# A change to a kernel

A Trainium2 kernel in raw Bass. Each change is traced through the code before it is run; then its result is given, and at the end why.

## The inputs

From the reference program:

~~~python
kernel_name = 'mk_prb_d2_jaxref_r8_fa9b73'
~~~

The reference program's inputs, by name, type and shape:

~~~text
L0_attn_x: float32 [4, 1024, 128]
L0_attn_Wqkv: float32 [128, 384]
L0_attn_bqkv: float32 [384]
L0_attn_Wout: float32 [128, 128]
L0_attn_bout: float32 [128]
L0_ffn_wqkv: float32 [24, 128]
L0_ffn_w1: float32 [8, 704, 128]
L0_ffn_w2: float32 [8, 128, 352]
L1_attn_W_in: float32 [128, 512]
L1_attn_conv_k: float32 [4, 128, 256]
L1_attn_conv_b: float32 [256]
L1_attn_W_x: float32 [256, 96]
L1_attn_W_dt: float32 [64, 256]
L1_attn_b_dt: float32 [256]
L1_attn_A_log: float32 [256, 16]
L1_attn_D: float32 [256]
L1_attn_W_out: float32 [256, 128]
L1_ffn_w_gate: float32 [352, 128]
L1_ffn_w_up: float32 [352, 128]
L1_ffn_w_down: float32 [128, 352]
~~~

## The kernel

This version passes the check below. Parts that the changes do not touch are left out, as marked.

~~~python
from contextlib import ExitStack
import numpy as np
import concourse.bass as bass
from concourse import mybir
F32 = mybir.dt.float32
BF16 = mybir.dt.bfloat16
I32 = mybir.dt.int32
U32 = mybir.dt.uint32
ALU = mybir.AluOpType
ACT = mybir.ActivationFunctionType
AX = mybir.AxisListType
P = 128
B, N = 4, 1024
TILES = N // P
HALF = N // 2
HEADS, DH = 16, 8
BAND = 64
NPAD = N + 2 * BAND
SETS = 4
HPS = HEADS // SETS
EXPERTS, F = 8, 352
CH = [(0, 128), (128, 128), (256, 96)]
DI, NST, DTR, TAPS = 256, 16, 64, 4
BLK = 16
NEG = -1.0e30
R_VALID = 9 * DH
R_MAX = R_VALID + 1
K_QK = R_VALID + 1
K_ALL = R_MAX + 3
def program(nc, x, Wqkv, bqkv, Wout, bout, wr, w1, w2, W_in, conv_k, conv_b, W_x, W_dt, b_dt, A_log, Dp, W_out,
            w_gate, w_up, w_down, out):
    parts_d = nc.dram_tensor("parts_d", [2, 3, P, N], BF16, kind="Internal").ap()
    maxp_d = nc.dram_tensor("maxp_d", [3 * HPS, N], BF16, kind="Internal").ap()
    b_d = nc.dram_tensor("b_d", [NST, N], F32, kind="Internal").ap()
    with ExitStack() as ctx:
        def sb(name, shape, dt=F32, where=ctx):
            return where.enter_context(nc.sbuf_tensor(name, shape, dt))
# ... lines 38 to 41 left out
        wqkv_s = sb("wqkv_s", [P, 3 * P])
# ... lines 43 to 46 left out
        wdx_s = sb("wdx_s", [P, 2, DI])
        wbc_in = sb("wbc_in", [P, 2, 3, 2 * NST])
        wo2_s = sb("wo2_s", [P, 2, P])
        wguT = sb("wguT", [P, 2 * F])
        wdT = sb("wdT", [P, 3, P])
        sel = sb("sel", [96, 2 * NST], BF16)
        ident = sb("ident", [P, P])
        identb = sb("identb", [P, P], BF16)
        minus = sb("minus", [P, P], BF16)
        minus_bc = sb("minus_bc", [96, 2, 96], BF16)
# ... lines 57 to 62 stand in the diff
        bo_b = sb("bo_b", [P, P])
        cb_s = sb("cb_s", [P, 2])
        bdt_s = sb("bdt_s", [P, 2])
        D_s = sb("D_s", [P, 2])
        A_s = sb("A_s", [P, 2, NST])
        iota8 = sb("iota8", [P, EXPERTS])
        eps_s = sb("eps_s", [P, 1])
        one_s = sb("one_s", [P, 1])
        x0 = sb("x0", [P, TILES, P])
        x1 = sb("x1", [P, TILES, P])
        xq = sb("xq", [P, TILES, P])
# ... lines 74 to 80 stand in the diff
        delta = sb("delta", [P, 2, N])
        du = sb("du", [P, 2, N])
        bcp = sb("bcp", [96, N], BF16)
        carry = sb("carry", [P, 2, NST])
        x_in = sb("x_in", [P, TILES, P])
        xn0 = sb("xn0", [P, TILES, P])
        stats = sb("stats", [P, TILES, 6])
        mv = [sb(f"mv{k}", [P, TILES, 2]) for k in range(2)]
        std = [sb(f"std{k}", [P, TILES]) for k in range(2)]
        rstd = [sb(f"rstd{k}", [P, TILES]) for k in range(2)]
# ... lines 91 to 99 left out
        with ExitStack() as sec:
            pt = [sb(f"pt{i}", [P, HPS, 2, P], F32, sec) for i in range(2)]
            negmax = sb("negmax", [P, TILES, HPS], F32, sec)
            nmr = sb("nmr", [P, TILES, HPS], F32, sec)
            nmp = sb("nmp", [P, TILES, 3, HPS], BF16, sec)
            nmT = sb("nmT", [3 * HPS, N], BF16, sec)
            turned = sb("turned", [P, HALF], F32, sec)
            rden = sb("rden", [P, HALF // 32], F32, sec)
            att = sb("att", [P, SETS, N], F32, sec)
# ... lines 109 to 116 left out
        with ExitStack() as sec:
            xn1 = sb("xn1", [P, TILES, P], F32, sec)
            xnT1 = sb("xnT1", [P, TAPS - 1 + N], F32, sec)
            bc = sb("bc", [96, N], F32, sec)
            bch = [sb(f"bch{i}", [96, N], BF16, sec) for i in range(2)]
            tqx = sb("tqx", [P, N], F32, sec)
            part = [sb(f"part{a}", [P, 3, N], BF16, sec) for a in range(2)]
# ... lines 124 to 151 left out
        ps = ctx.enter_context(nc.psum_tensor("ps", [P, 8, 512], F32))
        def bank(i, n=1):
            return ps[:, i:i + n, :].rearrange("p a b -> p (a b)")
        S = {name: sem(name) for name in SIGNALS}
# ... lines 156 to 160 left out
        def settle(eng):
            eng.sem_inc(S["settled"], 1)
        def barrier(eng, k):
            eng.sem_inc(S["section"], 1)
            eng.wait_ge(S["section"], 5 * k)
            settle(eng)
        def sections(eng, M, T, C):
# ... lines 168 to 183 left out
                M(j + 2, j + 1)
                barrier(eng, 9 + 3 * j)
            T(B - 1, B - 2, None)
            barrier(eng, 3 * B + 1)
            C(None, B - 1)
            barrier(eng, 3 * B + 2)
            M(None, B - 1)
            barrier(eng, 3 * B + 3)
            T(None, B - 1, None)
# ... lines 193 to 198 stand in the diff
            return y[g][:, :] if tb == 0 else du[:, g, 0:HALF]
        late_h = [xn0[:, 4 * g:4 * g + 4, :].rearrange("p i d -> p (i d)") for g in range(2)]
        def late_product(b0, n_, g):
            if n_ % 2 == 0:
                return delta[:, g, 0:HALF]
            if b0 is None:
                return pt[1][:, 2 * g:2 * g + 2, :, :].rearrange("p h j q -> p (h j q)")
            return xq[:, 4 * g:4 * g + 4, :].rearrange("p i d -> p (i d)")
        def late_output(n_, g):
# ... lines 208 to 227 left out
        def rounding(dve, chain, v, t):
            chain(dve.tensor_scalar(t.bitcast(I32), v.bitcast(I32), 0x7F800000, None, ALU.bitwise_and))
            chain(dve.tensor_scalar(t, t, 1.0, 1.5 * 2.0 ** 22, ALU.max, ALU.mult))
            chain(dve.scalar_tensor_tensor(out=v, in0=v, scalar=1.0 - 2.0 ** -24, in1=t, op0=ALU.mult, op1=ALU.add))
        def quantise(dve, chain, src, v, t, am, ri, n, least):
# ... lines 233 to 235 left out
            chain(dve.tensor_tensor(v3, src3, ri.unsqueeze(2).broadcast_to([P, n, BLK]), ALU.mult))
            rounding(dve, chain, v, t)
            chain(dve.tensor_tensor(v, v, t, ALU.subtract))
            chain(dve.tensor_tensor(v3, v3, am.unsqueeze(2).broadcast_to([P, n, BLK]), ALU.mult))
        @block.sync
        def _(sp):
# ... lines 242 to 244 left out
            def edge_rows():
                sp.wait_ge(S["rowset"], 3)
                sp.wait_ge(S["pad"], 2)
                for s in range(2):
                    k3 = ks[s]
                    sp.dma_start(qs[s][R_VALID:R_VALID + 1, :, :], ones_row[0:1, 0:N].unsqueeze(1).broadcast_to([1, HPS, N])).then_inc(S["rowdma"], 16)
                    sp.dma_start(k3[R_VALID:R_VALID + 1, :, :], rows[0:1, :].unsqueeze(1).broadcast_to([1, HPS, NPAD])).then_inc(S["rowdma"], 16)
                    for j in range(3):
                        sp.dma_start(k3[R_MAX + j:R_MAX + j + 1, :, :], ones_row[0:1, :].unsqueeze(1).broadcast_to([1, HPS, NPAD])).then_inc(S["rowdma"], 16)
# ... lines 254 to 266 left out
            def stack(a, s):
                for j in range(3):
                    src = parts_d[a, j, s * HPS * DH:(s + 1) * HPS * DH, :].rearrange("(h c) t -> c h t", c=DH)
                    for r in range(3):
                        row = (j * 3 + r if a == 0 else r * 3 + j) * DH
                        dst = qs[s % 2][row:row + DH, :, :] if a == 0 else ks[s % 2][row:row + DH, :, BAND:BAND + N]
                        sp.dma_start(dst, src).then_inc(S["stack_in"], 16)
            def load_b(b1, t, dst):
                tb, n_ = divmod(t, NST)
                w = b1 * 2 + tb
                for g in range(2):
                    sp.wait_ge(*product_made(w, n_ - RING, g))
                    settle(sp)
                sp.dma_start(dst, b_d[n_:n_ + 1, tb * HALF:(tb + 1) * HALF].broadcast_to([P, HALF]))\
# ... lines 281 to 286 left out
            def heads_out(b0):
                for a in range(2):
                    sp.wait_ge(S["hi_r"], b0 * 2 + a + 1)
                    settle(sp)
                    sp.wait_ge(S["mid_r"], b0 * 2 + a + 1)
                    settle(sp)
                    sp.wait_ge(S["lo_r"], b0 * 2 + a + 1)
                    settle(sp)
                    sp.dma_start(parts_d[a].rearrange("j p n -> p j n"), part[a][:, :, :]).then_inc(S["part_out"], 16)
                sp.wait_ge(S["part_out"], b0 * 32 + 32)
                settle(sp)
            def store_b(b1):
                sp.wait_ge(S["bc_r"], b1 * 2 + 1)
                settle(sp)
                sp.dma_start(b_d, bc[0:NST, :]).then_inc(S["b_out"], 16)
                sp.wait_ge(S["b_out"], b1 * 16 + 16)
                settle(sp)
                for t in range(RING):
                    load_b(b1, t, bs[t % RING][:, :])
            def M(b0, b1):
# ... lines 307 to 313 left out
                if b0 is not None:
                    sp.wait_ge(S["stack_in"], b0 * 16 * 72 + 16 * 36)
                    settle(sp)
            def T(b0, b1, ahead):
# ... lines 318 to 322 left out
                for s in range(SETS):
                    if b0 is not None:
                        v = b0 * SETS + s
                        sp.wait_ge(S["nmT_r"], nth("nmT_r", v))
                        settle(sp)
                        sp.dma_start(maxp_d, nmT[:, :]).then_inc(S["mp_out"], 16)
                        sp.wait_ge(S["mp_out"], v * 16 + 16 + 1)
                        settle(sp)
                        sp.dma_start(qs[s % 2][R_MAX:R_MAX + 3, :, :], maxp_d.rearrange("(j h) n -> j h n", j=3)).then_inc(S["mp_in"], 16)
                        sp.wait_ge(S["mp_in"], v * 16 + 16)
                        settle(sp)
                        if s == 1:
                            for s2 in range(2, 4):
                                sp.wait_ge(S["pv_p"], nth("pv_p", (b0 * SETS + s2 - 2) * TILES + TILES - 1))
                                settle(sp)
# ... lines 338 to 340 left out
                                settle(sp)
                            if b1 is not None:
                                sp.wait_ge(S["hqT_p"], nth("hqT_p", b1 * TILES + TILES - 1))
                                settle(sp)
                                for t in range(EARLY + 2, 2 * NST):
                                    load_b(b1, t, late_b(b0, t))
                if b1 is not None:
                    sp.wait_ge(S["fin_r"], b1 + 1)
                    settle(sp)
                    dst = out[b1:b1 + 1, :, :] if isinstance(b1, int) else out[bass.ds(b1, 1), :, :]
                    sp.dma_start(dst.rearrange("o (i p) d -> p (o i) d", p=P), x1[:, :, :]).then_inc(S["o_out"], 16)
                    if b0 is None:
                        sp.wait_ge(S["o_out"], b1 * 16 + 16)
                        settle(sp)
            sections(sp, M, T, C)
        @block.gpsimd
        def _(pool):
            n = 0
            def c(ins):
                nonlocal n
                n += 1
                ins.then_inc(S["cst"], 1)
                pool.wait_ge(S["cst"], n)
            c(pool.memset(ident[:, :], 0.0))
            c(pool.affine_select(out=ident[:, :], in_=ident[:, :], compare_op=ALU.not_equal, fill=1.0, base=0,
                                 pattern=[[-1, P]], channel_multiplier=1))
            c(pool.tensor_copy(identb[:, :], ident[:, :]))
            c(pool.memset(minus[:, :], 0.0))
            c(pool.affine_select(out=minus[:, :], in_=minus[:, :], compare_op=ALU.not_equal, fill=-1.0, base=0,
                                 pattern=[[-1, P]], channel_multiplier=1))
# ... lines 371 to 373 left out
                    c(pool.tensor_copy(minus_bc[r:r + 32, j, r:r + 32], minus[r:r + 32, r:r + 32]))
            c(pool.memset(mask_q[:, :], 0.0))
            c(pool.affine_select(out=mask_q[:, :], in_=mask_q[:, :], compare_op=ALU.is_ge, fill=NEG, base=0,
                                 pattern=[[1, 2 * P]], channel_multiplier=-1))
            c(pool.affine_select(out=mask_q[:, :], in_=mask_q[:, :], compare_op=ALU.is_ge, fill=NEG, base=2 * BAND,
                                 pattern=[[-1, 2 * P]], channel_multiplier=1))
            for r in (0, BAND):
                c(pool.tensor_copy(mask_h[r:r + BAND, :], mask_q[r:r + BAND, r:r + 3 * BAND]))
            c(pool.memset(mask_k[:, :], 0.0))
            c(pool.affine_select(out=mask_k[:, 0:P], in_=mask_k[:, 0:P], compare_op=ALU.is_ge, fill=NEG, base=0,
# ... lines 384 to 389 stand in the diff
            c(pool.iota(iota8[:, :], pattern=[[1, EXPERTS]], base=0, channel_multiplier=0, allow_small_or_imprecise_dtypes=True))
            c(pool.memset(sel[:, :], 0.0))
            for j in range(3):
                c(pool.affine_select(out=sel[:, :], in_=sel[:, :], compare_op=ALU.not_equal, fill=1.0, base=-32 * j,
                                     pattern=[[-1, 2 * NST]], channel_multiplier=1))
# ... lines 395 to 400 stand in the diff
            pool.memset(rows[:, :], 0.0).then_inc(S["rowset"], 1)
            pool.memset(ones_row[:, :], 1.0).then_inc(S["rowset"], 1)
            pool.wait_ge(S["rowset"], 2)
            pool.memset(rows[:, 0:BAND], NEG)
            pool.memset(rows[:, BAND + N:NPAD], NEG).then_inc(S["rowset"], 1)
            for name, k in CREDIT.items():
                pool.sem_inc(S[name], k)
            def add(b0, b1, t, g):
                tb, n_ = divmod(t, NST)
                if b0 is None:
# ... lines 411 to 413 left out
                if n_ == 0:
                    pool.wait_ge(S["ud_r"], w * 2 + g + 1)
                else:
                    pool.wait_ge(S["y_r"], nth("y_r", 2 * (w * NST + n_ - 1) + g))
                o = sum_of(tb, g)
                pool.tensor_tensor(o, o, hc[g][n_ % 2][:, :] if t < EARLY else late_output(n_, g), ALU.add).then_inc(S["y_r"], 1)
                if n_ == NST - 1:
                    pool.wait_ge(S["y_r"], nth("y_r", 2 * (w * NST + n_) + g))
                    pool.tensor_tensor(u[:, g, tb * HALF:(tb + 1) * HALF], o, sres[:, g, tb * HALF:(tb + 1) * HALF], ALU.mult).then_inc(S["yg_r"], 1)
            def make(b0, b1, t, g):
                tb, n_ = divmod(t, NST)
                w = b1 * 2 + tb
                pool.wait_ge(S["b_in"][n_ % RING], 16 * (w * (NST // RING) + n_ // RING + 1))
                pool.wait_ge(S["h_s"], nth("h_s", 2 * (w * NST + n_ - 2) + g))
# ... lines 428 to 433 stand in the diff
                        settle(pool)
                    pool.tensor_copy(x1[:, :, :], x0[:, :, :]).then_inc(S["x1_r"], 1)
                    pool.wait_ge(S["x1_r"], b1 + 1)
                    pool.wait_ge(S["u_r"], b1 * 4 + 2)
                    settle(pool)
                    pool.wait_ge(S["dl_r"], b1 * 2 + 1)
                    pool.tensor_tensor(du[:, :, 0:HALF], delta[:, :, 0:HALF], u[:, :, 0:HALF], ALU.mult).then_inc(S["du0_r"], 1)
                    pool.wait_ge(S["du0_r"], b1 + 1)
                    for g in range(2):
                        make(b0, b1, 0, g)
            def M(b0, b1):
                if b1 is None:
                    return
                for t in range(EARLY):
                    for g in range(2):
                        if t:
                            add(b0, b1, t - 1, g)
                        if t + 1 < EARLY:
                            make(b0, b1, t + 1, g)
                for g in range(2):
                    add(b0, b1, EARLY - 1, g)
# ... lines 455 to 457 left out
            def T(b0, b1, ahead):
# ... lines 459 to 463 left out
                def each(v):
                    return v.unsqueeze(2).broadcast_to([P, 2 * F // BLK, BLK])
# ... lines 466 to 479 left out
                if b0 is not None:
# ... lines 481 to 484 left out
                    both(add, EARLY)
                    back(0)
                    back(1)
                    both(add, EARLY + 1)
# ... lines 489 to 492 left out
                    for t in range(EARLY + 2, 2 * NST):
                        for g in range(2):
                            add(b0, b1, t, g)
# ... lines 496 to 508 left out
        def _(act):
# ... lines 510 to 519 left out
            for dst, src in (
                (wqkv_s[:, :], Wqkv), (win_x[:, :], W_in[:, 0:DI]), (wg_s[:, :], W_in[:, DI:2 * DI]), (conv_s[:, :, :], conv_k.rearrange("t i o -> i t o")),
# ... lines 522 to 524 left out
                (bv_b[:, :], bqkv[2 * P:3 * P].unsqueeze(0).broadcast_to([P, P])),
                (bo_b[:, :], bout.unsqueeze(0).broadcast_to([P, P])),
# ... lines 527 to 532 left out
            act.wait_ge(S["cst"], N_CST)
            for h in range(HPS):
                act.dma_start(wout_s[32 * h:32 * h + DH, :, :], Wout.rearrange("(s h c) n -> h c s n", h=HPS, c=DH)[h]).then_inc(S["w_in"], 16)
# ... lines 536 to 566 left out
            act.activation(A_s[:, :, :], al_s[:, :, :], ACT.Exp).then_inc(S["a_neg"], 1)
# ... lines 568 to 581 left out
            def C(b0, b1):
# ... lines 583 to 589 left out
                def dt_exp(h):
                    act.wait_ge(S["z_r"], b1 * 4 + 2 * h + 2)
                    act.activation(delta[:, :, h * HALF:(h + 1) * HALF], delta[:, :, h * HALF:(h + 1) * HALF], ACT.Exp).then_inc(S["ex_r"], 1)
# ... lines 593 to 602 left out
                if b0 is not None:
                    for h in range(2):
                        act.wait_ge(S["xnT_p"], b0 * 2 + h + 1)
                        act.copy(xnT[:, BAND + h * HALF:BAND + (h + 1) * HALF], bank(h)).then_inc(S["xnT_r"], 1)
# ... lines 607 to 614 left out
                if b0 is not None:
                    head_part(0, 1)
                    act.wait_ge(S["rexp_i"], b0 + 1)
                    act.activation(pr[:, :, :, :], pr[:, :, :, :], ACT.Exp).then_inc(S["rexp_o"], 1)
# ... lines 619 to 636 left out
                if b0 is not None:
                    act.wait_ge(S["two_i"], b0 + 1)
                    act.activation(pw[0][:, :], pw[0][:, :], ACT.Exp).then_inc(S["two_o"], 1)
# ... lines 640 to 651 left out
            def M(b0, b1):
                def decay(t, g):
# ... lines 654 to 658 left out
                    act.activation(decay_bank(g), delta[:, g, tb * HALF:(tb + 1) * HALF], ACT.Exp,
                                   scale=A_s[:, g, n_:n_ + 1]).then_inc(S["dA_r"], 1)
# ... lines 661 to 665 left out
                def through(tb):
                    for g in range(2):
                        if tb:
                            act.wait_ge(*product_made(b1 * 2, NST - 1, g))
                        act.mul(sum_of(tb, g), u[:, g, tb * HALF:(tb + 1) * HALF], D_s[:, g:g + 1]).then_inc(S["ud_r"], 1)
# ... lines 671 to 681 left out
                        keep(t, 1)
                        if t == NST - 1 and b0 is not None and b1 is not None:
                            through(1)
            def T(b0, b1, ahead):
                def minus_max(s):
                    v = b0 * SETS + s
                    act.wait_ge(S["nmT_p"], nth("nmT_p", v))
                    act.wait_ge(S["mp_out"], v * 16 + 1)
                    act.copy(nmT[:, :], bank(5).bitcast(BF16)[0:3 * HPS, :]).then_inc(S["nmT_r"], 1)
                def probs(s, i, par):
# ... lines 692 to 698 stand in the diff
                    n_ = t % NST
                    w = (b1 * 2 + 1) * NST + n_
                    act.wait_ge(S["h_s"], nth("h_s", 2 * w + g - 1))
                    act.activation(late_banks(b0)[0], delta[:, g, HALF:N], ACT.Exp, scale=A_s[:, g, n_:n_ + 1]).then_inc(S["dA_r"], 1)
                def first_pass(s):
                    if b1 is None:
                        return
                    for i in range(TILES):
                        j, f = i % 2, b1 * TILES + i
                        if b0 is None and s == 0 and i < 6:
                            late_decay(EARLY + i // 2, i % 2)
                        if s == 0:
# ... lines 711 to 715 left out
                            act.activation(tg[j][:, :], bank((6, 4)[j])[:, 0:F], ACT.Tanh, scale=0.5).then_inc(S["tg_r"], 1)
# ... lines 717 to 759 left out
        def _(pe):
            pe.wait_ge(S["cst"], N_CST)
# ... lines 762 to 805 left out
            def up(b0, k, gate):
# ... lines 807 to 815 left out
                pe.matmul(bank((2, 6)[k % 2] if gate else k % 2)[0:m, :], w1T[:, k // 3, gate * F + f0:gate * F + f0 + m],
                          xnT[:, BAND + tb * HALF:BAND + (tb + 1) * HALF], start=True, stop=True).then_inc(S["g_p" if gate else "a_p"], 1)
            def C(b0, b1):
# ... lines 819 to 839 left out
                def bc_less(j):
                    pe.wait_ge(S["bh_r"], b1 * 2 + j + 1)
                    for h in range(2):
                        t = pe.matmul(bank(h)[0:96, :], minus_bc[:, j, :], bch[j][:, h * HALF:(h + 1) * HALF],
                                      start=False, stop=True, skip_group_check=True)
                    t.then_inc(S["bc_p"], 1)
                def to_heads(a):
                    for h in range(2):
                        t = pe.matmul(bank(6 + h), wqkv_s[:, a * P:(a + 1) * P], xnT[:, BAND + h * HALF:BAND + (h + 1) * HALF],
                                      start=True, stop=True)
                    t.then_inc(S["qk_p"], 1)
                def heads_less(a, j):
                    pe.wait_ge(S[("hi_r", "mid_r")[j]], b0 * 2 + a + 1)
                    for h in range(2):
                        t = pe.matmul(bank(6 + h), minus[:, :], part[a][:, j, h * HALF:(h + 1) * HALF], start=False, stop=True, skip_group_check=True)
                    t.then_inc(S["qk_m"], 1)
                if b0 is not None:
                    turn(0, b0, "xnT_p")
                    pe.wait_ge(S["xnT_r"], b0 * 2 + 2)
# ... lines 859 to 868 stand in the diff
                    turn(1, b1, "xnT1_p")
                if b0 is not None:
# ... lines 871 to 877 stand in the diff
                    conv(0, 0)
                if b0 is not None:
                    heads_less(0, 1)
                if b1 is not None:
                    conv(1, 0)
                if b0 is not None:
                    pe.wait_ge(S["lo_r"], b0 * 2 + 1)
                    to_heads(1)
                if b1 is not None:
                    pe.wait_ge(S["xnT1_r"], b1 * 2 + 2)
                    conv(0, 1)
                if b0 is not None:
# ... lines 890 to 896 stand in the diff
                if b1 is not None:
                    conv(1, 1)
                    dt(1)
                    b_and_c()
                    pe.wait_ge(S["z_r"], b1 * 4 + 2)
                    gates(0)
                    bc_less(0)
                    if b0 is not None:
                        pe.wait_ge(S["lo_r"], b0 * 2 + 2)
                    gates(1)
# ... lines 907 to 910 left out
            def spread_c(b1, t, o):
# ... lines 912 to 914 left out
                pe.matmul(o, sel[:, NST + n_:NST + n_ + 1].broadcast_to([96, P]),
                          bcp[:, tb * HALF:(tb + 1) * HALF], start=True, stop=True).then_inc(S["cc_p"], 1)
            def add(b0, b1, t):
# ... lines 918 to 925 left out
            def M(b0, b1):
# ... lines 927 to 940 left out
                for e in range(2 * EXPERTS):
                    ts = steps(e) if b1 is not None else ()
                    up(b0, 3 * e, 1)
                    if len(ts) > 0:
                        spread_c(b1, ts[0], bank(4))
                        add(b0, b1, ts[0] - 1)
# ... lines 947 to 951 left out
                    if len(ts) > 1:
                        spread_c(b1, ts[1], bank(4))
                        add(b0, b1, ts[1] - 1)
# ... lines 955 to 960 left out
                if b1 is not None:
                    add(b0, b1, EARLY - 1)
                    if b0 is None:
                        pe.wait_ge(S["y_r"], nth("y_r", 2 * (b1 * 2 * NST + EARLY) - 1))
                for s in range(4):
                    down(2 * EXPERTS - 1, s)
            def T(b0, b1, ahead):
                def scores_q(s, i):
                    if b0 is None:
                        return
                    pe.wait_ge(S["max_r"], nth("max_r", (b0 * SETS + s) * TILES + i - 2))
                    for h in range(HPS):
# ... lines 973 to 979 stand in the diff
                                      skip_group_check=True)
                    t.then_inc(S["s1_p"], 1)
                def gate_turn(i):
                    f = b1 * TILES + i
                    pe.wait_ge(S["xqT_r"], nth("xqT_r", f - 2))
                    pe.transpose(bank(5)[:, (i % 2) * P:(i % 2 + 1) * P], xq[:, i, :], ident[:, :]).then_inc(S["xqT_p"], 1)
                def gate(i):
                    f = b1 * TILES + i
                    pe.wait_ge(S["xqT_r"], nth("xqT_r", f))
# ... lines 989 to 1013 left out
                def late_down():
# ... lines 1015 to 1020 left out
                    t.then_inc(S["ld_p"], 1)
                def first_pass(s):
                    if s >= 2 and b0 is not None:
                        pe.wait_ge(S["stack_in"], b0 * 16 * 72 + 16 * 18 * (s + 1))
                        pe.wait_ge(S["p_r"], nth("p_r", (b0 * SETS + 1) * TILES + TILES - 1))
# ... lines 1026 to 1030 left out
                    for i in range(TILES):
# ... lines 1032 to 1039 left out
                        if b0 is None and i % 2 == 0:
                            spread_c(b1, EARLY + i // 2, late_banks(b0)[1])
                            if i:
                                add(b0, b1, EARLY + i // 2 - 1)
# ... lines 1044 to 1047 left out
                def turn_max(s):
# ... lines 1049 to 1053 left out
                        pe.wait_ge(S[name], nth(name, b1 * TILES + TILES - 1))
                    pe.wait_ge(S["nmT_r"], nth("nmT_r", v - 1))
                    pe.wait_ge(S["nm_lo"], v + 1)
                    for i in range(TILES):
                        t = pe.transpose(bank(5).bitcast(BF16)[0:3 * HPS, i * P:(i + 1) * P],
                                         nmp[:, i, :, :].rearrange("p j h -> p (j h)"), identb[:, :])
                    t.then_inc(S["nmT_p"], 1)
                def second_pass(s):
                    if b0 is None:
                        return
# ... lines 1064 to 1075 stand in the diff
                        if i % 4 == 0:
                            if s % 2 == 0:
                                pe.wait_ge(S["nmT_r"], nth("nmT_r", b0 * SETS + s + 1))
# ... lines 1079 to 1088 stand in the diff
                    if b1 is not None and s == 0:
                        pe.wait_ge(S["hb_r"], nth("hb_r", b1 * TILES + TILES - 1))
                    if b1 is not None and s == 2:
                        pe.wait_ge(S["hqT_r"], nth("hqT_r", b1 * TILES + TILES - 1))
                        pe.wait_ge(S["res_r"], nth("res_r", b1 * TILES + TILES - 1))
                    late = {(0, 0): 0, (1, 0): 1, (2, 0): 2, (2, 4): 3, (3, 0): 4, (3, 4): 5}
                    scores_k(0)
                    for i in range(TILES):
                        if b1 is not None and (s, i) in late:
                            spread_c(b1, EARLY + late[s, i], late_banks(b0)[1])
# ... lines 1099 to 1103 left out
                if b0 is None:
                    first_pass(0)
                    for t in range(EARLY + 4, 2 * NST):
                        spread_c(b1, t, late_banks(b0)[1])
                        add(b0, b1, t - 1)
                    add(b0, b1, 2 * NST - 1)
# ... lines 1110 to 1134 left out
        def _(dve):
# ... lines 1136 to 1148 left out
            def spread_of(k, src, at, link):
# ... lines 1150 to 1152 left out
                settle(dve)
# ... lines 1154 to 1185 left out
            def C(b0, b1):
                link0, n0 = chain("link0", None if b0 is None else b0 * N_LINK0)
                link1, n1 = chain("link1", None if b1 is None else b1 * N_LINK1)
                def least_z(h):
                    dve.wait_ge(S["dt_p"], b1 * 2 + h + 1)
                    for g in range(2):
                        dve.tensor_scalar(delta[:, g, h * HALF:(h + 1) * HALF], bank(4 - 2 * h + g), bdt_s[:, g:g + 1], 20.0, ALU.add, ALU.min)\
                            .then_inc(S["z_r"], 1)
                bv3 = bv_b[:, :].rearrange("p (h c) -> p h c", h=HEADS).unsqueeze(1)
# ... lines 1195 to 1197 left out
                    dve.memset(xnT1[:, 0:TAPS - 1], 0.0).then_inc(S["xs_pad"], 1)
                if b0 is not None:
                    dve.wait_ge(S["rt_p"], b0 + 1)
                    dve.tensor_copy(rt[:, :, :], bank(2)[:, 0:TILES * 24].rearrange("p (i c) -> p i c", i=TILES)).then_inc(S["rt_r"], 1)
                    dve.wait_ge(S["rt_r"], b0 + 1)
                    sh = [P, TILES, EXPERTS, EXPERTS]
                    rq = rt[:, :, 0:8].unsqueeze(3).broadcast_to(sh)
                    rk = rt[:, :, 8:16].unsqueeze(2).broadcast_to(sh)
                    rv = rt[:, :, 16:24].unsqueeze(2).broadcast_to(sh)
                    mx, num, dn = r64
# ... lines 1208 to 1217 stand in the diff
                    if b1 is not None:
                        dve.wait_ge(S["x1_r"], b1 + 1)
                        dve.wait_ge(S["xn1_r"], b1 * 2 + 2)
                    dve.tensor_tensor(x0[:, :, :], x_in[:, :, :], bo_b[:, :].unsqueeze(1).broadcast_to([P, TILES, P]), ALU.add)\
                        .then_inc(S["x0_in"], 1)
                    dve.wait_ge(S["rexp_o"], b0 + 1)
                    link0(dve.tensor_reduce(dn[:, :, :], pr[:, :, :, :], AX.X, ALU.add))
                    link0(dve.tensor_tensor(pr[:, :, :, :], pr[:, :, :, :], rv, ALU.mult))
                    link0(dve.tensor_reduce(num[:, :, :], pr[:, :, :, :], AX.X, ALU.add))
                    link0(dve.reciprocal(dn[:, :, :], dn[:, :, :]))
                    link0(dve.tensor_tensor(num[:, :, :], num[:, :, :], dn[:, :, :], ALU.mult))
                    settle(dve)
# ... lines 1230 to 1232 left out
                    settle(dve)
# ... lines 1234 to 1245 left out
                if b0 is not None:
                    dve.wait_ge(S["two_o"], b0 + 1)
                    link0(dve.tensor_scalar(pw[1][:, :], pw[0][:, :], 1.0, None, ALU.add))
# ... lines 1249 to 1251 left out
                    io = iota8[:, :].unsqueeze(1).broadcast_to(s3)
                    link0(dve.tensor_tensor(score[:, :, :], io, topf[:, :, 0:1].broadcast_to(s3), ALU.is_equal))
                    link0(dve.tensor_tensor(eqs[:, :, :], io, topf[:, :, 1:2].broadcast_to(s3), ALU.is_equal))
                    link0(dve.tensor_tensor(score[:, :, :], score[:, :, :], pw[1][:, :].unsqueeze(2).broadcast_to(s3), ALU.mult))
                    link0(dve.tensor_tensor(eqs[:, :, :], eqs[:, :, :], pw[2][:, :].unsqueeze(2).broadcast_to(s3), ALU.mult))
                    link0(dve.tensor_tensor(score[:, :, :], score[:, :, :], eqs[:, :, :], ALU.add))
                if b1 is not None:
# ... lines 1259 to 1261 left out
                    dve.tensor_copy(bch[1][:, :], bank(0, 2)[0:96, :]).then_inc(S["bh_r"], 1)
                    for h in range(2):
                        dh = delta[:, :, h * HALF:(h + 1) * HALF]
                        dve.wait_ge(S["sp_r"], b1 * 2 + h + 1)
                        dve.tensor_scalar(dh, dh, 0.001, 0.1, ALU.max, ALU.min).then_inc(S["dl_r"], 1)
                        if h == 0:
                            dve.wait_ge(S["bc_p"], b1 * 3 + 3)
                            dve.tensor_copy(bcp[:, :], bank(0, 2)[0:96, :]).then_inc(S["bc_r"], 1)
                    dve.wait_ge(S["dl_r"], b1 * 2 + 2)
# ... lines 1271 to 1277 stand in the diff
                    dve.wait_ge(S["bc_r"], b1 * 2 + 2)
                    assert n1[0] == N_LINK1, n1
            def finish(b1, tb):
                w = b1 * 2 + tb
                dve.wait_ge(S["y_r"], nth("y_r", 2 * (w + 1) * NST - 1))
                for g in range(2):
                    uh = u[:, g, tb * HALF:(tb + 1) * HALF]
                    dve.scalar_tensor_tensor(out=uh, in0=uh, scalar=D_s[:, g:g + 1], in1=bank(2 * tb + g),
                                             op0=ALU.mult, op1=ALU.add).then_inc(S["yy_r"], 1)
                    dve.wait_ge(S["yy_r"], tb * 2 + g + 1)
                    dve.tensor_tensor(uh, uh, sres[:, g, tb * HALF:(tb + 1) * HALF], ALU.mult).then_inc(S["yg_r"], 1)
            def M(b0, b1):
# ... lines 1290 to 1300 left out
                def gather(e):
# ... lines 1302 to 1307 left out
                    for s in range(4):
                        xa = x0[:, tb * 4 + s, :]
                        t = dve.scalar_tensor_tensor(out=xa, in0=out_bank(tb, e)[:, s * P:(s + 1) * P],
                                                     scalar=score[:, tb * 4 + s, e:e + 1], in1=xa, op0=ALU.mult, op1=ALU.add)
                    t.then_inc(S["o_r"], 1)
                def scan(t, g):
# ... lines 1314 to 1321 left out
                    dve.tensor_tensor_scan(hs[g][n_ % 2][:, :], decay_bank(g), dBu[g][n_ % 2][:, :], carry[:, g, n_:n_ + 1] if tb else 0.0,
                                           ALU.mult, ALU.add).then_inc(S["h_s"], 1)
# ... lines 1324 to 1370 left out
            def T(b0, b1, ahead):
                def maxima(s, i):
# ... lines 1373 to 1375 left out
                    dve.tensor_reduce(negmax[:, i, :], bank(2 * (i % 2), 2).rearrange("p (h k) -> p h k", h=HPS)[:, :, 0:3 * BAND], AX.X, ALU.max,
                                      negate=True).then_inc(S["max_r"], 1)
                def gated(i):
                    f = b1 * TILES + i
                    dve.wait_ge(S["tg_r"], f + 1)
                    dve.scalar_tensor_tensor(out=tg[i % 2][:, :], in0=tg[i % 2][:, :], scalar=1.0, in1=bank((6, 4)[i % 2])[:, 0:F],
                                             op0=ALU.add, op1=ALU.mult).then_inc(S["tgg_r"], 1)
# ... lines 1383 to 1397 left out
                def result(i):
                    dve.wait_ge(S["dn_p"], nth("dn_p", b1 * TILES + i))
                    dve.tensor_tensor(x1[:, i, :], x1[:, i, :], bank(6 + i % 2)[:, 0:P], ALU.add).then_inc(S["res_r"], 1)
                def late_result():
                    dve.wait_ge(S["ld_p"], b1 + 1)
                    dve.wait_ge(S["res_r"], nth("res_r", b1 * TILES + TILES - 1))
                    xa = x1[:, 4:8, :]
                    dve.tensor_tensor(xa, xa, bank(6).rearrange("p (i d) -> p i d", i=4), ALU.add).then_inc(S["fin_r"], 1)
                def late_scan(k, g):
# ... lines 1407 to 1413 left out
                    dve.tensor_tensor_scan(late_h[g], late_banks(b0)[0], late_product(b0, n_, g), carry[:, g, n_:n_ + 1],
                                           ALU.mult, ALU.add).then_inc(S["h_s"], 1)
# ... lines 1416 to 1465 left out
                def share(s, half):
# ... lines 1467 to 1472 left out
                    link(dve.reciprocal(rden[:, :], turned[:, :].rearrange("p (b c) -> p b c", c=32)[:, :, DH]))
                    link(dve.transpose(turned[:, :].rearrange("p (b c) -> p b c", c=32),
                                       rden[:, :].unsqueeze(2).broadcast_to([P, HALF // 32, 32])))
# ... lines 1476 to 1503 left out
                def second_passes_2():
                    late_scan(2, 0)
                    if ahead is not None:
                        dve.wait_ge(S["x_in"], ahead * 16 + 16)
                        settle(dve)
# ... lines 1509 to 1537 left out
                if ahead is not None:
                    ahead_normalise(ahead)
                if b0 is not None:
                    for h in range(2):
                        dve.wait_ge(S["wo_p"], b0 * 2 + h + 1)
                        xa = x0[:, 4 * h:4 * h + 4, :]
                        dve.tensor_tensor(xa, xa, bank(h).rearrange("p (i d) -> p i d", i=4), ALU.add).then_inc(S["x0_r"], 1)
                        if h == 0 and b1 is not None:
                            late_result()
                    dve.wait_ge(S["x0_r"], b0 * 2 + 2)
# ... lines 1548 to 1554 stand in the diff
N_LINK1 = 11
CREDIT = {"pv_p": 2, "p_r": 2, "max_r": 2, "att_r": 2, "o_c": 2, "nmT_p": 1, "nmT_r": 1, "mp_out": 1, "xqT_r": 2, "gu_p": 2, "tgg_r": 2, "q_done": 2, "hb_r": 2,
          "hqT_r": 2, "dn_p": 2, "res_r": 2, "sa_r": 2, "h_r": 4, "o_r": 1, "hc_r": 4, "y_r": 4,
          "yg_r": 2, "dBu0_r": 4, "dBu1_r": 4, "h_s": 4}
SIGNALS = (
    "std0_r", "std1_r", "xn0_r", "xn1_r", "link0", "link1", "dBu0_r", "dBu1_r", "ln0", "ln1", "q_scale",
    "q_round", "den_r", "g_p", "a_p", "cc_p", "settled", "section", "h_s", "st_tr", "rowset",
    "pad", "rowdma", "stack_in", "x_in", "hi_r", "mid_r", "lo_r", "b_out", "part_out", "nmT_r", "mp_out", "mp_in", "pv_p",
    "res_r", "o_out", "cst", "x1_r", "hc_r", "yy_r", "y_r", "q_over", "q_done", "w_in", "a_neg",
    "st_cp", "wg_t", "wg_c", "xnT1_p", "xnT1_r", "xnT_p", "xnT_r", "conv_p", "u_r", "qk_p",
    "rexp_i", "rexp_o", "mg_t", "mg_c", "mg_p", "link2", "bc_p", "bc_r", "bh_r", "ex_r", "z_r", "gate_p", "gate_r", "qk_m", "two_i", "two_o", "sp_r", "h_r", "sa_r", "dA_r",
# ... lines 1566 to 1572 stand in the diff
        'L1_attn_D', 'L1_attn_W_out', 'L1_ffn_w_gate', 'L1_ffn_w_up', 'L1_ffn_w_down']
# ... lines 1574 to 1580 stand in the diff
        arrays[f"in_{name}"] = a
        args.append(nc.dram_tensor(f"in_{name}", a.shape, mybir.dt.from_np(a.dtype), kind="ExternalInput").ap())
    args.append(nc.dram_tensor("out_0", (B, N, P), F32, kind="ExternalOutput").ap())
    program(nc, *args)
    r = run_bass_kernel_spmd(nc, [arrays], core_ids=[0])
    return r.results[0]["out_0"]
~~~

## The check

Each version is built for the chip and then run in the instruction-level simulator with its race detector on. The run must end, and the outputs must be finite and agree with the reference within bounds. A version can fail by a data race, a semaphore race, a deadlock, NaN or inf, wrong values, a read of memory that it has not written, or a refusal by the build. The simulator fills memory that was never written with NaN and refuses most reads of bytes that still belong to an earlier tile.

## Change 1, to the kernel above

~~~diff
--- before.py
+++ after.py
@@ -57,6 +57,7 @@
         mask_q = sb("mask_q", [P, 2 * P], BF16)
         mask_h = sb("mask_h", [P, 3 * BAND], BF16)
         mask_k = sb("mask_k", [P, 2 * P], BF16)
+        mask_c = sb("mask_c", [P, 3 * BAND], BF16)
         zerob = sb("zerob", [P, P], BF16)
         bqk = sb("bqk", [P, 2])
         bv_b = sb("bv_b", [P, P])
@@ -74,7 +75,8 @@
         xnT = sb("xnT", [P, NPAD])
         qs = [sb(f"qs{s}", [P, HPS, N], BF16) for s in range(2)]
         ks = [sb(f"ks{s}", [P, HPS, NPAD], BF16) for s in range(2)]
-        vaug = sb("vaug", [P, TILES + 1, HEADS, DH + 1])
+        vaug = sb("vaug", [P, TILES, HEADS, DH + 1])
+        vhalf = [sb(f"vhalf{k}", [P, TILES, HEADS, DH + 1]) for k in range(2)]
         score = sb("score", [P, TILES, EXPERTS])
         sres = sb("sres", [P, 2, N])
         u = sb("u", [P, 2, N])
@@ -193,6 +195,8 @@
             barrier(eng, 3 * B + 4)
         def rounder(b0, k):
             return tq[:, :] if b0 is not None or k % 2 == 0 else pt[0][:, :, :, :].rearrange("p h j q -> p (h j q)")[:, 0:2 * F]
+        def probs_of(i):
+            return pt[i % 2][:, :, :, :].rearrange("p h j q -> p (h j q)")[:, 0:3 * HPS * BAND].rearrange("p (h k) -> p h k", h=HPS)
         def decay_bank(g):
             return bank((5, 7)[g])
         def sum_of(tb, g):
@@ -384,6 +388,13 @@
                                  pattern=[[-1, P]], channel_multiplier=1))
             c(pool.affine_select(out=mask_k[:, P:2 * P], in_=mask_k[:, P:2 * P], compare_op=ALU.is_ge, fill=NEG, base=0,
                                  pattern=[[1, P]], channel_multiplier=-1))
+            c(pool.memset(mask_c[:, 0:P], 0.0))
+            c(pool.affine_select(out=mask_c[:, 0:P], in_=mask_c[:, 0:P], compare_op=ALU.is_ge, fill=NEG, base=BAND,
+                                 pattern=[[1, P]], channel_multiplier=-1))
+            c(pool.affine_select(out=mask_c[:, 0:P], in_=mask_c[:, 0:P], compare_op=ALU.is_ge, fill=NEG, base=BAND,
+                                 pattern=[[-1, P]], channel_multiplier=1))
+            c(pool.tensor_copy(mask_c[0:BAND, P:P + BAND], mask_k[0:BAND, P:P + BAND]))
+            c(pool.tensor_copy(mask_c[BAND:P, P:P + BAND], mask_k[BAND:P, BAND:P]))
             c(pool.memset(zerob[:, :], 0.0))
             c(pool.memset(eps_s[:, :], 1e-5))
             c(pool.memset(one_s[:, :], 1.0))
@@ -395,6 +406,8 @@
             c(pool.memset(wout_s[:, :, :], 0.0))
             c(pool.memset(xnT[:, :], 0.0))
             c(pool.memset(vaug[:, :, :, DH:DH + 1], 1.0))
+            for k in range(2):
+                c(pool.memset(vhalf[k][BAND * (1 - k):P - BAND * k, :, :, :], 0.0))
             assert n == N_CST
             for s in range(2):
                 pool.memset(ks[s][:, :, :], 0.0).then_inc(S["pad"], 1)
@@ -428,6 +441,13 @@
                 pool.tensor_tensor(dBu[g][n_ % 2][:, :] if t < EARLY else late_product(b0, n_, g), du[:, g, tb * HALF:(tb + 1) * HALF],
                                    bs[n_ % RING][:, :] if t < EARLY else late_b(b0, t), ALU.mult).then_inc(S[("dBu0_r", "dBu1_r")[g]], 1)
             def C(b0, b1):
+                if b0 is not None:
+                    pool.wait_ge(S["v_r"], b0 * 2 + 2)
+                    settle(pool)
+                    for k in range(2):
+                        r = slice(BAND * k, BAND * (k + 1))
+                        pool.tensor_copy(vhalf[k][r, :, :, :], vaug[r, :, :, :]).then_inc(S["vh_r"], 1)
+                    pool.wait_ge(S["vh_r"], b0 * 2 + 2)
                 if b1 is not None:
                     if not (isinstance(b1, int) and b1 == 0):
                         pool.wait_ge(S["o_out"], b1 * 16)
@@ -692,7 +712,7 @@
                     w = (b0 * SETS + s) * TILES + i
                     act.wait_ge(S["s2_p"], w + 1)
                     act.wait_ge(S["pv_p"], nth("pv_p", w - 2))
-                    act.activation(pt[par][:, :, :, :], bank(2 * par, 2), ACT.Exp, scale=float(DH) ** -0.5).then_inc(S["p_r"], 1)
+                    act.activation(probs_of(par), bank(2 * par, 2).rearrange("p (h k) -> p h k", h=HPS)[:, :, 0:3 * BAND], ACT.Exp, scale=float(DH) ** -0.5).then_inc(S["p_r"], 1)
                 def late_decay(t, g):
                     if b1 is None:
                         return
@@ -859,10 +879,9 @@
                     for i in range(TILES):
                         t = pe.matmul(bank(2)[:, i * 24:(i + 1) * 24], xnT[:, BAND + i * P:BAND + (i + 1) * P], wrT[:, :], start=True, stop=True)
                     t.then_inc(S["rt_p"], 1)
-                    pe.matmul(bank(3)[:, 0:P], xnT[:, N:N + P], wqkv_s[:, 2 * P:3 * P], start=True, stop=True).then_inc(S["v_p"], 1)
                     to_heads(0)
                     for j in range(TILES):
-                        t = pe.matmul(bank(4 + j // 4)[:, (j % 4) * P:(j % 4 + 1) * P], xnT[:, j * P:(j + 1) * P], wqkv_s[:, 2 * P:3 * P],
+                        t = pe.matmul(bank(4 + j // 4)[:, (j % 4) * P:(j % 4 + 1) * P], xnT[:, BAND + j * P:BAND + (j + 1) * P], wqkv_s[:, 2 * P:3 * P],
                                       start=True, stop=True)
                     t.then_inc(S["v_p"], 1)
                 if b1 is not None:
@@ -871,7 +890,6 @@
                     heads_less(0, 0)
                     if b1 is not None:
                         pe.wait_ge(S["rt_r"], b0 + 1)
-                        pe.wait_ge(S["v_r"], b0 * 3 + 1)
                 if b1 is not None:
                     pe.wait_ge(S["xs_pad"], b1 + 1)
                     pe.wait_ge(S["xnT1_r"], b1 * 2 + 1)
@@ -890,7 +908,7 @@
                     heads_less(1, 0)
                 if b1 is not None:
                     if b0 is not None:
-                        pe.wait_ge(S["v_r"], b0 * 3 + 3)
+                        pe.wait_ge(S["v_r"], b0 * 2 + 2)
                     dt(0)
                 if b0 is not None:
                     heads_less(1, 1)
@@ -973,7 +991,8 @@
                         o = bank(2 * (i % 2) + h // 2)[:, (h % 2) * 256:(h % 2) * 256 + 3 * BAND]
                         for r in (0, BAND):
                             pe.matmul(o[r:r + BAND, :], qs[s % 2][0:K_QK, h, i * P + r:i * P + r + BAND],
-                                      ks[s % 2][0:K_QK, h, i * P + r:i * P + r + 3 * BAND], start=True, stop=False, skip_group_check=True)
+                                      ks[s % 2][0:K_QK, h, i * P + r:i * P + r + 3 * BAND], start=(h % 2 == 0), stop=False,
+                                      skip_group_check=True)
                     for k in range(2):
                         o = bank(2 * (i % 2) + k).rearrange("p (h k) -> p h k", h=2)[:, :, 0:3 * BAND]
                         t = pe.matmul(o, identb[:, :], mask_h[:, :].unsqueeze(1).broadcast_to([P, 2, 3 * BAND]), start=False, stop=True,
@@ -1064,12 +1083,18 @@
                     base = (b0 * SETS + s) * TILES
                     def scores_k(i):
                         pe.wait_ge(S["p_r"], nth("p_r", base + i - 2))
-                        for h in range(HPS):
-                            o = bank(2 * (i % 2) + h // 2)[:, (h % 2) * 256:(h % 2) * 256 + 256]
-                            q = qs[s % 2][0:K_ALL, h, i * P:(i + 1) * P]
-                            pe.matmul(o, identb[:, :], mask_k[:, :], start=True, stop=False)
-                            for j in range(2):
-                                t = pe.matmul(o[:, j * P:(j + 1) * P], ks[s % 2][0:K_ALL, h, (i + j) * P:(i + j + 1) * P], q, start=False, stop=(j == 1))
+                        q, k = qs[s % 2], ks[s % 2]
+                        for n in range(2):
+                            o = bank(2 * (i % 2) + n).rearrange("p (h k) -> p h k", h=2)
+                            pe.matmul(o[:, :, 0:3 * BAND], identb[:, :], mask_c[:, :].unsqueeze(1).broadcast_to([P, 2, 3 * BAND]), start=True,
+                                      stop=False, skip_group_check=True)
+                            for h in range(2):
+                                pe.matmul(o[:, h, 0:P], k[0:K_ALL, 2 * n + h, i * P + BAND:i * P + BAND + P], q[0:K_ALL, 2 * n + h, i * P:(i + 1) * P],
+                                          start=False, stop=True, skip_group_check=True)
+                            for h in range(2):
+                                for r, kc, qc in ((0, P + BAND, BAND), (BAND, 0, 0)):
+                                    t = pe.matmul(o[r:r + BAND, h, P:P + BAND], k[0:K_ALL, 2 * n + h, i * P + kc:i * P + kc + BAND],
+                                                  q[0:K_ALL, 2 * n + h, i * P + qc:i * P + qc + BAND], start=False, stop=True, skip_group_check=True)
                         t.then_inc(S["s2_p"], 1)
                     def values(i):
                         o = bank(4 + i // 4)
@@ -1079,10 +1104,14 @@
                             pe.wait_ge(S["o_c"], nth("o_c", (b0 * SETS + s) * 2 + i // 4 - 2))
                             pe.matmul(o, identb[:, :], zerob[:, :].unsqueeze(1).broadcast_to([P, 4, P]), start=True, stop=True, skip_group_check=True)
                         pe.wait_ge(S["p_r"], nth("p_r", base + i))
-                        for j in range(2):
-                            for h in range(HPS):
-                                t = pe.matmul(o[32 * h:32 * h + DH + 1, (i % 4) * P:(i % 4 + 1) * P], vaug[:, i + j, s * HPS + h, :],
-                                              pt[i % 2][:, h, j, :], start=False, stop=(j == 1), skip_group_check=True)
+                        c0 = (i % 4) * P
+                        for h in range(HPS):
+                            t = pe.matmul(o[32 * h:32 * h + DH + 1, c0:c0 + P], vaug[:, i, s * HPS + h, :], probs_of(i)[:, h, 0:P],
+                                          start=False, stop=True, skip_group_check=True)
+                        for k, to, qc in ((0, i + 1, BAND), (1, i - 1, 0)):
+                            for h in range(HPS if 0 <= to < TILES else 0):
+                                t = pe.matmul(o[32 * h:32 * h + DH + 1, c0 + qc:c0 + qc + BAND], vhalf[k][:, to, s * HPS + h, :],
+                                              probs_of(i)[:, h, P:P + BAND], start=False, stop=True, skip_group_check=True)
                         t.then_inc(S["pv_p"], 1)
                     pe.wait_ge(S["mp_in"], (b0 * SETS + s + 1) * 16)
                     pe.wait_ge(S["max_r"], nth("max_r", (b0 * SETS + s // 2 * 2 + 1) * TILES + TILES - 1))
@@ -1208,10 +1237,7 @@
                     link0(dve.tensor_tensor(pr[:, :, :, :], rq, rk, ALU.mult))
                     link0(dve.tensor_reduce(mx[:, :, :], pr[:, :, :, :], AX.X, ALU.max))
                     dve.tensor_tensor(pr[:, :, :, :], pr[:, :, :, :], mx[:, :, :].unsqueeze(3).broadcast_to(sh), ALU.subtract).then_inc(S["rexp_i"], 1)
-                    dve.wait_ge(S["v_p"], b0 * 2 + 1)
-                    dve.tensor_tensor(vaug[:, TILES:TILES + 1, :, 0:DH], bank(3)[:, 0:P].rearrange("p (j h c) -> p j h c", j=1, h=HEADS),
-                                      bv3, ALU.add).then_inc(S["v_r"], 1)
-                    dve.wait_ge(S["v_p"], b0 * 2 + 2)
+                    dve.wait_ge(S["v_p"], b0 + 1)
                     for k in range(2):
                         dve.tensor_tensor(vaug[:, 4 * k:4 * k + 4, :, 0:DH], bank(4 + k).rearrange("p (j h c) -> p j h c", j=4, h=HEADS),
                                           bv3.broadcast_to([P, 4, HEADS, DH]), ALU.add).then_inc(S["v_r"], 1)
@@ -1271,7 +1297,7 @@
                     dve.tensor_tensor(du[:, :, HALF:N], delta[:, :, HALF:N], u[:, :, HALF:N], ALU.mult).then_inc(S["du_r"], 1)
                 if b0 is not None:
                     dve.wait_ge(S["x0_in"], b0 + 1)
-                    dve.wait_ge(S["v_r"], b0 * 3 + 3)
+                    dve.wait_ge(S["v_r"], b0 * 2 + 2)
                     assert n0[0] == N_LINK0, n0
                 if b1 is not None:
                     dve.wait_ge(S["du_r"], b1 + 1)
@@ -1548,7 +1574,7 @@
             sections(dve, M, T, C)
 N_W = 22
 STAGES = 6
-N_CST = 28
+N_CST = 35
 RING = 4
 EARLY = 26
 N_LINK0 = 18
@@ -1566,7 +1592,7 @@
     "nmT_p", "s2_p", "p_r", "xqT_p", "gu_p", "xqT_r", "gt_p", "hb_r", "tg_r", "hqT_p", "dn_p", "hqT_r", "o_c",
     "q_w", "xs_pad", "rt_p", "v_p", "rt_r", "v_r", "dt_p", "o_r", "o_p", "max_r", "s1_p", "tgg_r", "nm_lo",
     "att_r", "wo_p", "stz", "wg_in", "x0_in", "dl_r", "du_r", "carry_r", "yg_r", "nm_hi", "nm_rest", "nm_mid", "x0_r",
-    "fin_r", "ld_p", "ud_r", "du0_r",
+    "fin_r", "ld_p", "vh_r", "ud_r", "du0_r",
 )
 _INS = ['L0_attn_x', 'L0_attn_Wqkv', 'L0_attn_bqkv', 'L0_attn_Wout', 'L0_attn_bout', 'L0_ffn_wqkv', 'L0_ffn_w1', 'L0_ffn_w2',
         'L1_attn_W_in', 'L1_attn_conv_k', 'L1_attn_conv_b', 'L1_attn_W_x', 'L1_attn_W_dt', 'L1_attn_b_dt', 'L1_attn_A_log',
@@ -1574,7 +1600,7 @@
 def kernel(**inputs):
     import concourse.bacc as bacc
     from concourse.bass_utils import run_bass_kernel_spmd
-    nc = bacc.Bacc("TRN2", target_bir_lowering=False, num_devices=1)
+    nc = bacc.Bacc("TRN2", target_bir_lowering=False, num_devices=1, dynamic_dma_scratch_size=4096)
     arrays, args = {}, []
     for name in _INS:
         a = np.ascontiguousarray(inputs[name])
~~~

### Trace

1. Hunks in order.
- `mask_c` is added, [128,192] bf16.
- `vaug` loses a block and `vhalf[0..1]` is added, each [128,8,16,9] fp32.
- `probs_of(i)` views the first 768 floats of `pt[i%2]` as [128,4,192].
- Pool setup gains 5 mask steps and 2 `vhalf` memsets.
- Pool `C` copies half blocks, with the new semaphore `vh_r`.
- ACT's `probs` reads 192 of every 256 columns.
- PE `C` drops the bank 3 V matmul, aligns V, and recounts `v_p` and `v_r`.
- `scores_q` changes its start flag, and `scores_k` and `values` are rewritten.
- DVE drops one bias add and changes waits.
- `N_CST` becomes 35, and the scratch is set to 4096.

2. Setup count. The mask takes memset, select, select, copy, copy, which is 5. `vhalf` takes 2. 28+7=35 matches `N_CST`, and each step passes through `c`, which waits for its own completion. For k=0 the memset covers rows 64:128, for k=1 rows 0:64. The complements are written by the copies in `C`.

3. Is the centre mask right? The output partition is the key p and the column is the query c. The selects keep 64-p+c>=0 and 64+p-c>=0, so |p-c|<=64. The keys come from `i * P + BAND`, which is token iP, and the queries are token iP. This is the band.

4. Side mask. Rows 0:64 hold keys at padded iP+192, token iP+128+p, with queries iP+64+c. The band requires p<=c. The source `mask_k[0:BAND, P:P+BAND]` keeps c-p>=0, so it agrees. Rows 64:128 hold keys at padded iP, token iP-64+p', with queries iP+c. The band requires c<=p'. The source `mask_k[BAND:P, BAND:P]` lies in the half selected by pattern -1 and multiplier 1. Its condition is on p-c, and both offsets of 64 cancel. Every column of `mask_c` is written on all rows.

5. Bounds. At i=7 the right keys are 896+192 to 896+256=1152, exactly `NPAD`. At i=0 the left keys are 0:64, the pad. The `rows` NEG value there meets the ones row of `qs`, so the probability is 0.

6. PSUM bits in `scores_k`. Per bank, the mask matmul with `start=True` clears the bank on all four quadrants and sets columns 0:192 and 256:448. The Trainium skill's PSUM page gives that zero region. The later matmuls have start=False and land inside those columns: 0:128, then 128:192 by row halves. Each addition therefore meets a set bit. Output partitions start at 0 and 64. Both halves contract over partitions 0:76, so they are not different row tiles. The moving width is 2*192=384, at most 512, and all operands are bf16.

7. `scores_q`: could start=False at odd h add to stale data? At h=0, r=0 clears quadrants 0 and 1 and r=64 clears quadrants 2 and 3, over the whole bank. At h=1, columns 256:448 are clear and are overwritten. h=2 and h=3 do the same in the next bank. The mask then adds to both heads. In the old form, h=1's start cleared h=0's bits, so the mask replaced that head's scores and its maximum was poor. Softmax hides such a shift. The new maximum is the true one.

8. ACT. The input is bank(2*par,2) as [128,4,256] cut to 192, matching head 2n+h at column h*256. Nothing unwritten is read. The output has the same shape, [128,4,192]. The wait on `pv_p` for w-2 still protects the `pt` slot, and the `s2_p` increment is on the last matmul of bank n=1.

9. `values`, i=0. The centre uses `vaug[:, 0]`. k=0 uses `vhalf[0][:, 1]` into queries 64:128. k=1 has to=-1 and is skipped. The last `t` exists. At i=3 both sides run: `vhalf[0][:,4]` has rows 0:64 real, and `vhalf[1][:,2]` has rows 64:128 real, tokens 320..383, the keys before 384. At i=7, k=0 is skipped and its pad probabilities are zero anyway. The opposite rows of each side tile are multiplied by zeros, and the probabilities are finite because the true maximum is subtracted. The ones column is copied too, so the denominator counts each key once. `o` was zeroed with start=True beforehand, so all adds land on set bits.

10. V production. xnT[:, BAND+jP : ...] gives tokens jP, ending at 64+1024, within bounds. It follows the `xnT_r` wait for both halves. `v_p` rises once per batch and DVE waits b0+1. `v_r` rises twice, and PE, DVE and Pool all wait b0*2+2. For b0=0 that is 2, for b0=1 it is 4. The dropped `v_r` wait protected bank 3 from DVE's read, and that read is gone. Banks 4 and 5 remain protected before `dt(0)`.

11. Could Pool's early wait lock? Pool now waits `v_r` before producing `x1_r`. DVE's `x1_r` wait comes after its two vaug adds. The adds need `v_p`, which follows `xnT_r` and earlier PE work in the printed lines. DVE's `rexp_i` increment and the two link0 steps before it need no Pool result in the printed lines. Some lines of ACT and DVE `C` are left out. No cycle appears in what is printed.

12. `vhalf` ordering. Pool waits `vh_r` at b0*2+2 before its barrier, and PE reads only in T, so the writes have landed. In the next C, Pool overwrites. The last PE readers raise `pv_p`. DVE's `wo_p` wait for bank results precedes the barrier, and `wo_p` follows those matmuls in PE program order, where MATMULs complete in order. DVE's next vaug write follows Pool's finished copies through the barriers. Both `vh_r` increments come from Pool and only their total is awaited.

13. Space. `vhalf` adds 2*8*16*9*4=9216 B and `mask_c` adds 384 B, while `vaug` drops 576 B: net 9024 B. The Trainium skill's SBUF page counts 16 KiB of descriptor scratch, so 4096 would release 12288 B, more than the growth. The scratch serves DMAs issued from the Pool queue, and no printed Pool line issues one. Whether the builder accepts the argument is not shown.

14. Weighing. No fault is found. The riskiest new access is PE's read of `vhalf` in T, closed by `pool.wait_ge(S["vh_r"], b0 * 2 + 2)` before the barrier. The residual risks are the scratch argument and unseen users of `v_r` or `v_p`. The forecast is that the version passes.

Verdict before the run: it passes the check (chance of passing: 88 in 100).

### Result

The version passed the check. It also gave the right result on a Trainium2 chip.

## Why change 1 passed

A near version failed with a data race:

~~~text
PsumBankConflict: PSUM bank conflict (core 0): PE WRITE(ps) and the earlier PE WRITE(ps) both use PSUM bank 4, partitions 0-31, and nothing orders them: the earlier instruction is PE instruction #646 and engine PE is only synchronized with PE instructions through #618. PSUM collision: two Tensor Engine matmuls from different row tiles (stationary operands at SBUF partitions 0 and 64, tiling mode 64x32) write the same PSUM bank quadrant (partitions 0-8 and 0-8) without ordering. The PE array runs different row tiles of one tiling mode concurrently; on trn2 this is NRT error 1004 (PSUM_COLLISION) at 4 or more fp32 columns per matmul and silently wrong sums at 1-2 columns.
[cut]
~~~

From that version to this one (the hunks that bear on the fault; 4 others are left out):

~~~diff
--- before.py
+++ after.py
@@ -406,4 +407,6 @@
             c(pool.memset(xnT[:, :], 0.0))
             c(pool.memset(vaug[:, :, :, DH:DH + 1], 1.0))
+            for k in range(2):
+                c(pool.memset(vhalf[k][BAND * (1 - k):P - BAND * k, :, :, :], 0.0))
             assert n == N_CST
             for s in range(2):
@@ -439,4 +442,11 @@
                                    bs[n_ % RING][:, :] if t < EARLY else late_b(b0, t), ALU.mult).then_inc(S[("dBu0_r", "dBu1_r")[g]], 1)
             def C(b0, b1):
+                if b0 is not None:
+                    pool.wait_ge(S["v_r"], b0 * 2 + 2)
+                    settle(pool)
+                    for k in range(2):
+                        r = slice(BAND * k, BAND * (k + 1))
+                        pool.tensor_copy(vhalf[k][r, :, :, :], vaug[r, :, :, :]).then_inc(S["vh_r"], 1)
+                    pool.wait_ge(S["vh_r"], b0 * 2 + 2)
                 if b1 is not None:
                     if not (isinstance(b1, int) and b1 == 0):
@@ -1099,8 +1109,8 @@
                             t = pe.matmul(o[32 * h:32 * h + DH + 1, c0:c0 + P], vaug[:, i, s * HPS + h, :], probs_of(i)[:, h, 0:P],
                                           start=False, stop=True, skip_group_check=True)
-                        for r, to, qc in ((0, i + 1, BAND), (BAND, i - 1, 0)):
+                        for k, to, qc in ((0, i + 1, BAND), (1, i - 1, 0)):
                             for h in range(HPS if 0 <= to < TILES else 0):
-                                t = pe.matmul(o[32 * h:32 * h + DH + 1, c0 + qc:c0 + qc + BAND], vaug[r:r + BAND, to, s * HPS + h, :],
-                                              probs_of(i)[r:r + BAND, h, P:P + BAND], start=False, stop=True, skip_group_check=True)
+                                t = pe.matmul(o[32 * h:32 * h + DH + 1, c0 + qc:c0 + qc + BAND], vhalf[k][:, to, s * HPS + h, :],
+                                              probs_of(i)[:, h, P:P + BAND], start=False, stop=True, skip_group_check=True)
                         t.then_inc(S["pv_p"], 1)
                     pe.wait_ge(S["mp_in"], (b0 * SETS + s + 1) * 16)
~~~

The weakest place is the pair of side matmuls in `values`, which each add the border keys' share for 64 of the tile's 128 queries into the same bank as the centre. In the near version their operands were `vaug[r:r + BAND, to, ...]` and `probs_of(i)[r:r + BAND, ...]`, so the stationary operand started at partition 0 for one side and 64 for the other. The message names exactly that: "stationary operands at SBUF partitions 0 and 64, tiling mode 64x32", both writing bank 4, partitions 0-8, with nothing ordering them. For h=0 those are the rows of `o[32 * h:32 * h + DH + 1, ...]`; bank 4 is `bank(4 + i // 4)` for i below 4.

The rule stands in the message and in the PSUM page: matmuls from different row tiles of one tiling mode may not write one PSUM bank quadrant at the same time, and software must keep them apart.

The passing version contracts over all 128 partitions with `vhalf[k][:, to, s * HPS + h, :]` and `probs_of(i)[:, h, P:P + BAND]`. No second row tile exists. The sum stays right because the memset of `vhalf[k][BAND * (1 - k):P - BAND * k, ...]` zeroes the other 64 rows, and the Pool copy fills only `r`. `pool.wait_ge(S["vh_r"], b0 * 2 + 2)` completes the copies before Pool's section barrier. The version also gave the right result on a chip.

The trace in hindsight. The forecast was right. Steps 2 and 9 hold the arithmetic: complementary zero rows, full-partition operands, each key counted once. The row-tile question was put only to the score matmuls, in step 6; step 9 never asked it of `values`, where the near version failed, so the central reason for `vhalf` is missing.

Step 7 holds by the PSUM page's bit rules: in the old form the mask replaced the scores of the even head in each bank, and with the new flags it adds to both heads. No run shown compares the maxima.

Steps 11 and 12 rested partly on left-out lines, as did step 13 on the scratch argument; the result settles that the build accepts it and the buffers fit, and that no deadlock or race was found.

To carry over. When a matmul is split by contraction rows into one PSUM bank and quadrant, check the start partition of every stationary operand: slices at 0 and 64 are different row tiles and, in one tiling mode, need ordering, while a zero-padded operand over all 128 partitions stays in one.
